# A change to a kernel

A Trainium2 kernel in raw Bass. Each change is traced through the code before it is run; then its result is given, and at the end why.

## The inputs

From the reference program:

~~~python
kernel_name = 'mk_xattn_ffn_d1_seqx_r4_6f6e0c'
~~~

The reference program's inputs, by name, type and shape:

~~~text
x: float32 [8, 512, 512]
ctx_512: float32 [8, 1601, 128]
L0_xattn_Wq: float32 [512, 512]
L0_xattn_Wkv_expand: float32 [1024, 128]
L0_xattn_Wout: float32 [512, 512]
L0_ffn_router_w: float32 [4096, 512]
L0_ffn_router_b: float32 [4096]
L0_ffn_expert_w: float32 [8, 512, 512]
L0_ffn_expert_b: float32 [8, 512]
~~~

## The kernel

This version passes the check below. Parts that the changes do not touch are left out, as marked.

~~~python
from contextlib import ExitStack
import concourse.bass as bass
from concourse import mybir
ALU = mybir.AluOpType
ACT = mybir.ActivationFunctionType
F32 = mybir.dt.float32
F32R = mybir.dt.float32r
BF16 = mybir.dt.bfloat16
AX_X = mybir.AxisListType.X
P = 128
B, S, H = 8, 512, 512
NH, HD = 16, 32
KC = H // P
QB = S // P
HC = P // HD
NE, O = 8, 512
NT = B * S // P
NB = B * KC
UNITS = QB * 2
LEAD = 2
AHEAD = 3
STACK = 3 * HD
SHIFT_ROWS = 2
# ... lines 24 to 28 left out
def build(nc, x, ctxT, wqT, wkvT, woT, routerT, router_b, expertT, expert_b, out):
    ctx = ExitStack()
    with ctx:
        def sem(name):
            return ctx.enter_context(nc.semaphore(name))
        size = {F32: 4, F32R: 4, BF16: 2}
        start = (nc.sbuf_base + 63) // 64 * 64
        class Place:
            def __init__(self, at):
                self.at = at
            def __call__(self, name, shape, dtype, at=None):
# ... lines 40 to 42 left out
                if at is None:
                    at = self.at
# ... lines 45 to 47 left out
        keep = Place(start)
        ident = keep("ident", [P, P], F32)
        c_all = keep("c_all", [P, NT, NE], F32)
# ... lines 51 to 56 stand in the diff
        eps = keep("eps", [P, 1], F32)
        zero = keep("zero", [P, 1], F32)
        turn = keep("turn", [P, 1], F32)
        att = Place(keep.at)
# ... lines 61 to 64 left out
        xt = att("xt", [P, QB, H], F32)
        xnT_h = att("xnT_h", [P, KC, S], F32R)
        xnT_l = att("xnT_l", [P, KC, S], F32R)
        ctx_raw = att("ctx_raw", [P, S], F32)
# ... lines 69 to 71 left out
        v_sb = att("v_sb", [P, QB, H], F32)
        qk = att("qk", [P, 4, S], F32R)
        QH, QL, KH, KL = range(4)
        qk_st = [att(f"qk_st{i}", [P, 2, HC, S], F32R) for i in range(KC)]
        pT_at = att.at
        pT = [att(f"pT{kb}", [P, HC, S - kb * P], F32) for kb in range(QB)]
        pT_end = att.at
# ... lines 79 to 94 stand in the diff
        wo_raw = raw("wo_raw", [P, KC, H], F32)
        ffn = Place(keep.at)
# ... lines 97 to 121 left out
        nbias = ffn("nbias", [P, 2], F32)
# ... lines 123 to 131 left out
        bias = Place(logits_at)
# ... lines 133 to 142 left out
        x1 = nc.dram_tensor("x1", [NT * P, H], F32, kind="Internal").ap()
        pairs = [ctx.enter_context(nc.psum_tensor(f"pair{i}", [P, 2, 512], F32)) for i in range(2)]
# ... lines 145 to 154 stand in the diff
        best_ps = taken_ps[2]
# ... lines 156 to 163 stand in the diff
            ew_hi ew_lo ew_lo_pool eb_in eb_hi eb_lo c_hi_ok xe_in ln3_st ln3_var ln3_rs en_ok eT_mm eT_hi eT_lo pad_z c_put cT_mm cT_ok cb_mm
            y_mm acc y_out
        """.split()
        names += [f"raw{e}_in" for e in range(NE)]
        s = {n: sem(n) for n in names}
        def some(value):
            return not isinstance(value, int) or value > 0
        POOL_LO = 3
        COUNTS = NE
        SUMS = NE - 1
        FIRSTS = (NE - 1) * 3
        FIRST_GROUPS = ((1, 2), (3, 4), (5, 6), (7,))
        FIRST_DONE = (0, 6, 6, 12, 12, 18, 18, 21)
        def f32(ap):
            return ap.bitcast(F32)
        def three(pe, dst, lh, ll, rh, rl, start, stop):
            pe.matmul(dst, lh, rh, start=start, stop=False)
            pe.matmul(dst, lh, rl, start=False, stop=False)
            return pe.matmul(dst, ll, rh, start=False, stop=stop)
        def target(c, v):
            k = v + LEAD
# ... lines 185 to 214 stand in the diff
            body(0, True, True, True)
            with eng.Fori(1, B - 2) as b:
                body(b, False, True, True)
            body(B - 2, False, True, False)
            body(B - 1, False, False, False)
            epilogue()
        block = ctx.enter_context(nc.Block())
        @block.sync
        def _(sp):
            sp.dma_start(xt[:], x[0:S, :].rearrange("(i p) h -> p i h", p=P)).then_inc(s["x_in"], 16)
            sp.dma_start(ctx_raw[:], ctxT[0:P, :]).then_inc(s["ctx_in"], 16)
# ... lines 226 to 264 stand in the diff
                        for e in range(early):
                            sp.dma_start(w_raw[:, e], r_v[:, e]).then_inc(s[f"raw{e}_in"], 16)
            def load_block(t, i, name):
                if some(t * 16):
# ... lines 269 to 276 stand in the diff
                sp.dma_start(bias_raw[0:NE, :], router_b).then_inc(s["bias_in"], 16)
                for e in range(early, NE):
                    sp.dma_start(w_raw[:, e], r_v[:, e]).then_inc(s[f"raw{e}_in"], 16)
                load_block(1, 1, "xb_in")
                sp.wait_ge(s["bias_zero"], 1)
                for k in range(BIAS_PARTS):
# ... lines 283 to 298 stand in the diff
                        sp.wait_ge(s["hT_mm"], t + i + 1)
# ... lines 300 to 326 left out
        def _(pe):
            def freed(task, k):
                for name in {"Q": ("q_hi", "q_lo"), "K": ("k_hi", "k_lo"), "V": ("v_ok",),
                             "LNT": ("xT_hi", "xT_lo"), "WO": ("x1_ok",)}[task]:
                    pe.wait_ge(s[name], k + 1)
            def norm_turn(g, i, bank):
                pe.wait_ge(s["xn_ok"], g + 1)
                for k in range(KC):
                    mm = pe.transpose(j_ps[bank][:, k * P:(k + 1) * P], xt[:, i, k * P:(k + 1) * P], ident[:])
                mm.then_inc(s["xT_mm"], 1)
# ... lines 337 to 345 left out
            def keys(c, b, bank):
                if c == 0:
                    pe.wait_ge(s["ctx_split"], (b + 1) * 2)
                cols = slice(c * P, (c + 1) * P)
                three(pe, j_ps[bank][:], wkv_h[:, cols], wkv_l[:, cols], ctx_h[:], ctx_l[:], True, True)\
                    .then_inc(s["k_mm"], 1)
            def values(kb):
                rows = slice(kb * P, (kb + 1) * P)
# ... lines 354 to 368 stand in the diff
                u = n * UNITS + v
                i, pair = block_of(v), v % 2
# ... lines 371 to 391 stand in the diff
                w = S - kb * P
                if v == 0:
                    pe.wait_ge(s["rows_in"], (n + 1) * (16 * SHIFT_ROWS))
                if some(u):
                    pe.wait_ge(s["exps"], u)
                for j in range(2):
                    hh = 2 * pair + j
# ... lines 399 to 401 left out
            def values_of(n, c, b, kb):
                pe.wait_ge(s["causal"], n * UNITS + 2 * kb + 2)
                pe.wait_ge(s["v_ok"], b * QB + kb + 1)
                if kb == 0:
                    if some(n):
# ... lines 407 to 420 stand in the diff
                    freed("LNT", i - 2)
                norm_turn(i, i, i % 2)
            pe.wait_ge(s["w_hi"], 1)
            pe.wait_ge(s["w_lo"], 1)
# ... lines 425 to 436 left out
            pe.wait_ge(s["const_mask"], 3)
            for v in range(UNITS):
                scores(0, 0, v)
            turn_maxima(0, 0)
# ... lines 441 to 448 stand in the diff
            pe.wait_ge(s["w_hi"], 3)
# ... lines 450 to 502 stand in the diff
                pe.wait_ge(s[ok], t + 1)
# ... lines 504 to 589 left out
        def _(act):
# ... lines 591 to 593 left out
            def turned_tokens(g, i, bank):
                act.wait_ge(s["xT_mm"], g + 1)
                act.activation(xnT_h[:, :, i * P:(i + 1) * P], j_ps[bank][:].rearrange("p (k q) -> p k q", k=KC), ACT.Copy)\
                    .then_inc(s["xT_hi"], 1)
            def hi_of(n, part, name, bank):
                act.wait_ge(s[name + "_mm"], n + 1)
                if some(n * (16 * STACK_DMAS)):
                    act.wait_ge(s["stacked0"], n * (16 * STACK_DMAS))
# ... lines 602 to 618 stand in the diff
            for i in range(1, QB):
                turned_tokens(i, i, i % 2)
            hi_of(0, KH, "k", 0)
            hi_of(0, QH, "q", 1)
# ... lines 623 to 660 stand in the diff
                    if e == 1:
                        hi_block(0, 0, "hT_mm", "lg_mm", "hT_hi")
            def hi_block(t, i, mm, used, hi):
                act.wait_ge(s[mm], t + 1)
# ... lines 665 to 702 left out
            def normed(t, i):
                act.wait_ge(s["ln2_nb"], t - 1)
                act.activation(xb[i][:], xb[i][:], ACT.Identity, scale=rstd[:, i:i + 1], bias=nbias[:, i:i + 1])\
                    .then_inc(s["hn_ok"], 1)
# ... lines 707 to 767 left out
        def _(dve):
# ... lines 769 to 776 left out
            def normed(g, slot, src, dst, name, ok):
                dve.wait_ge(s[name + "_rs"], (g + 1) * 2)
                dve.tensor_scalar(dst, src, moments[:, slot, 0:1], rstd[:, slot:slot + 1], ALU.subtract, ALU.mult)\
                    .then_inc(s[ok], 1)
            def lo_weight(k, dst, src, hi):
                dve.wait_ge(s["w_hi"], k + 1)
                dve.tensor_tensor(dst[:], src[:], f32(hi[:]), ALU.subtract).then_inc(s["w_lo"], 1)
            def block_statistics(b, i):
                if i == 0:
                    dve.wait_ge(s["x_in"], (b + 1) * 16)
                statistics(b * QB + i, i, xt[:, i, :], "ln")
                mean_variance(b * QB + i, i, "ln")
            def norm_block(i):
                normed(i, i, xt[:, i, :], xt[:, i, :], "ln", "xn_ok")
            def turned_tokens(g, i, bank):
                dve.wait_ge(s["xT_hi"], g + 1)
                cols = slice(i * P, (i + 1) * P)
                dve.tensor_tensor(xnT_l[:, :, cols], j_ps[bank][:].rearrange("p (k q) -> p k q", k=KC),
                                  f32(xnT_h[:, :, cols]), ALU.subtract).then_inc(s["xT_lo"], 1)
            def lo_of(n, part, name, bank):
                dve.wait_ge(s[name + "_hi"], n + 1)
                full, hi = j_ps[bank], f32(qk[:, part - 1])
                if name == "q":
                    dve.scalar_tensor_tensor(qk[:, part], full[:], SCALE, hi, ALU.mult, ALU.subtract)\
                        .then_inc(s["q_lo"], 1)
                else:
                    dve.tensor_tensor(qk[:, part], full[:], hi, ALU.subtract).then_inc(s["k_lo"], 1)
            def maxima(n, c, v):
# ... lines 805 to 809 left out
                at = 2 * pair * QB + i
                dve.tensor_reduce(nmax[:, c % 2, at:at + QB + 1:QB], s_ps[:, :, 0:(i + 1) * P], AX_X, ALU.max, negate=True)\
                    .then_inc(s["negmax"], 1)
            def lo_shift(n):
                dve.wait_ge(s["nm_hi"], n + 1)
                if some(n * (16 * SHIFT_ROWS)):
# ... lines 816 to 834 stand in the diff
            norm_block(1)
# ... lines 836 to 849 left out
            lo_shift(0)
# ... lines 851 to 888 stand in the diff
                norm2(0, 0)
                residual(B - 1, 0, 0)
# ... lines 891 to 914 left out
            def split_bias():
# ... lines 916 to 922 left out
                dve.tensor_copy(bias_parts[rows, 1, :], bias_rest[rows, :]).then_inc(s["bias_split"], 1)
                dve.wait_ge(s["bias_split"], 2)
# ... lines 925 to 931 stand in the diff
                at = t * STEPS
# ... lines 933 to 1074 left out
                    dve.tensor_tensor(xb[i][:], b_ps[:], xb[i][:], ALU.add).then_inc(s["acc"], 1)
# ... lines 1076 to 1109 left out
        def _(pool):
# ... lines 1111 to 1130 left out
                pool.tensor_tensor(ctx_h[:], ctx_raw[:], zero[:].broadcast_to([P, S]), ALU.add).then_inc(s["ctx_split"], 1)
                pool.wait_ge(s["ctx_split"], b * 2 + 1)
                pool.tensor_tensor(ctx_l[:], ctx_raw[:], f32(ctx_h[:]), ALU.subtract).then_inc(s["ctx_split"], 1)
            def constants():
                pool.tensor_tensor(ident_r[:], ident[:], zero[:].broadcast_to([P, P]), ALU.add).then_inc(s["const_mask"], 1)
                pool.tensor_tensor(mask_r[:], mask_raw[:], zero[:].broadcast_to([P, P]), ALU.add).then_inc(s["const_mask"], 1)
                rows = slice(STACK, STACK + SHIFT_ROWS)
                pool.wait_ge(s["const_mask"], 3)
                for k, st in enumerate(qk_st):
# ... lines 1140 to 1153 stand in the diff
                    pool.wait_ge(s[NORMED[name]], g + 1 - SLOTS[name])
                r = rstd[:, slot:slot + 1]
# ... lines 1156 to 1184 stand in the diff
                diag = pT[kb][:, pair:pair + 2, 0:P]
# ... lines 1186 to 1205 stand in the diff
            deviation(0, 0, "ln2")
# ... lines 1207 to 1219 left out
            deviation(1, 1, "ln2")
            with pool.Fori(0, NT // 2 - 1) as pair:
# ... lines 1222 to 1228 stand in the diff
                pool.tensor_tensor(w_l[:, e], w_raw[:, e], f32(w_h[:, e]), ALU.subtract)\
                    .then_inc(s["ew_lo_pool"], 1)
# ... lines 1231 to 1273 left out
~~~

## The check

Each version is built for the chip and then run in the instruction-level simulator with its race detector on. The run must end, and the outputs must be finite and agree with the reference within bounds. A version can fail by a data race, a semaphore race, a deadlock, NaN or inf, wrong values, a read of memory that it has not written, or a refusal by the build. The simulator fills memory that was never written with NaN and refuses most reads of bytes that still belong to an earlier tile. The race detector takes semaphore waits and drains, with what follows from them, as order. Queue order serves between TensorE's matmuls and transposes, except in the row-tile case below; on another engine it does not order a compute instruction's write after an earlier compute instruction's read, whatever the distance. It also counts as data races, when nothing orders them, two engines on one PSUM bank and 32-partition quadrant, reads included; two matmuls from different row tiles of one tiling mode into one bank and quadrant; and two Pool instructions in which different Q7 cores both read or both write the same 16 partitions, the cores being counted from each operand's start partition. A wait on an engine's compute instruction covers its earlier compute instructions. Most reads of SBUF or PSUM bytes last written under another tensor's name are refused, padding included.

## Change 1, to the kernel above

~~~diff
--- before.py
+++ after.py
@@ -51,6 +51,7 @@
         stats = keep("stats", [P, QB, 6], F32)
         moments = keep("moments", [P, QB, 2], F32)
         rstd = keep("rstd", [P, QB], F32)
+        nmean = keep("nmean", [P, QB], F32)
         minus_one = keep("minus_one", [P, 1], F32)
         half = keep("half", [P, 1], F32)
         minus_half = keep("minus_half", [P, 1], F32)
@@ -79,16 +80,17 @@
         nmax = att("nmax", [P, 2, HC * QB], F32)
         nm_h = att("nm_h", [P, P], F32R)
         nm_l = att("nm_l", [P, P], F32R)
-        mask_raw = att("mask_raw", [P, P], F32)
         ident_r = att("ident_r", [P, P], F32R)
         mask_r = att("mask_r", [P, P], F32R)
         ones = att("ones", [P, HD], F32)
-        o_sb = att("o_sb", [P, S], F32)
+        acc = att("acc", [P, HC, S - P], F32)
+        mask_raw = att("mask_raw", [P, P], F32, at=att.at - 4 * HC * (S - P))
+        o_sb = [att(f"o_sb{i}", [P, S], F32) for i in range(3)]
         oT_h = att("oT_h", [P, KC, S], F32R)
         oT_l = att("oT_l", [P, KC, S], F32R)
         wo_h = att("wo_h", [P, KC, H], F32R)
         wo_l = att("wo_l", [P, KC, H], F32R)
-        xr = att("xr", [P, QB, H], F32)
+        xr = att("xr", [P, 2, H], F32)
         raw = Place(pT_at)
         wq_raw = raw("wq_raw", [P, KC, H], F32)
         wkv_raw = raw("wkv_raw", [P, 2 * H], F32)
@@ -145,10 +147,10 @@
         ps = [ctx.enter_context(nc.psum_tensor(f"ps{i}", [P, 512], F32)) for i in range(4, 8)]
         s_ps = pairs[0]
         e_ps = pairs[1]
-        r_ps = pairs[0][0:HC * QB, 0, S - P:S]
         j_ps = ps[2:4]
         o_ps = ps[0]
         d_ps = ps[1]
+        r_ps = d_ps[0:HC * QB, 0:P]
         l_ps = [pairs[i // 2][:, i % 2, :] for i in range(4)]
         h_ps = ps[0]
         taken_ps = [ps[1][:], ps[2][:], ps[3][:]]
@@ -156,8 +158,8 @@
         c_ps = ps[2]
         b_ps = ps[1]
         names = """
-            const_z const_one const_mask wkv_in wq_in wo_in w_hi w_lo x_in ctx_in ln_st ln_var ln_rs ln_centred xn_ok xT_mm xT_hi xT_lo ctx_split q_mm q_hi q_lo
-            k_mm k_hi k_lo stacked0 stacked1 st_ones v_mm v_ok scores negmax turned nm_hi nm_lo rows_in shifted exps causal pv
+            const_z const_one const_mask wkv_in wq_in wo_in w_hi w_lo x_in ctx_in ln_st ln_var ln_rs ln_nm ln_nb xn_ok xT_mm xT_hi xT_lo ctx_split q_mm q_hi q_lo
+            k_mm k_hi k_lo stacked0 stacked1 st_ones v_mm v_ok scores negmax turned nm_hi nm_lo rows_in shifted exps causal added pv summed
             recips o_ok o_hi o_lo wo_mm x1_ok xr_in x1_out
             fw_hi fw_lo bias_in bias_zero bias_split bias_rest_ok bias_put sel_z sel_ok xb_in ln2_st ln2_var ln2_rs ln2_nm ln2_nb hn_ok
             hT_mm hT_hi hT_lo lg_mm lg_ok top best_ok gap_ok th_ok second_ok u_ok w2_ok count first_step c_sum c_half c_ok
@@ -185,30 +187,21 @@
             return 1 + k // UNITS, k % UNITS
         def block_of(v):
             return QB - 1 - v // 2
-        def fillers(c, v, first, last):
-            found = []
-            if v < KC and not (last and c > 0):
-                found.append(("Q", v))
-            if c == 0 and v < QB:
-                found.append(("V", v))
-            if v == 5 and not (last and c > 0):
-                found.append(("K", None))
-            if c == 1 and not first:
-                found.append(("WO", v))
-            return found
-        def openers(c, v, first, last):
-            found = []
-            if v == 1 and not (first and c == 0):
-                found.append(("PV", QB - 1))
-            if v == 6 and not (last and c == KC - 1):
-                found.append(("R", None))
-            if v in (4, 6, 7):
-                found.append(("PV", (4, 6, 7).index(v)))
-            if c == 0 and not last:
-                found += [("LNT", i) for i in {4: (0,), 6: (1,), 7: (2, 3)}.get(v, ())]
-            return found
-        def lnt_bank(i):
-            return 1 if i == QB - 1 else 0
+        TURN = 6
+        LAST = 7
+        QUERY = {0: 0, 2: 1, 3: 2, 4: 3}
+        KEY = 5
+        VALUE = {0: 0, 2: 1, 3: 2, 4: 3}
+        SUMMED = 1
+        TURNED = {6: (0, 1), 7: (2, 3)}
+        OUT_BUF = (0, 1, 2, 0)
+        DIVIDED = {1: (0, 176), 2: (176, 352), 3: (352, 512)}
+        SPLIT = {(0, 6): -1, (3, 0): 0, (3, 1): 1, (3, 6): 2}
+        ADDS = 2 * (QB - 1)
+        def key_bank(c):
+            return 1 if c in (1, 2) else 0
+        def out_block(c, v):
+            return 2 * (c - 1) + v // QB, v % QB
         SLOTS = {"ln": QB, "ln2": 2, "ln3": 2}
         NORMED = {"ln": "xn_ok", "ln2": "hn_ok", "ln3": "en_ok"}
         def over_batches(eng, body, epilogue):
@@ -226,39 +219,63 @@
             sp.dma_start(wkv_raw[:], wkvT).then_inc(s["wkv_in"], 16)
             sp.dma_start(wq_raw[:], wqT.rearrange("(c p) n -> p c n", p=P)).then_inc(s["wq_in"], 16)
             sp.dma_start(wo_raw[:], woT.rearrange("(c p) n -> p c n", p=P)).then_inc(s["wo_in"], 16)
-            def stack(n, c, stored=0):
+            def rows(n, c):
+                sp.wait_ge(s["nm_hi"], n + 1)
+                sp.wait_ge(s["nm_lo"], n + 1)
+                for k, part in enumerate((nm_h, nm_l)):
+                    row = slice(STACK + k, STACK + k + 1)
+                    sp.dma_start(f32(qk_st[c][row, 0].rearrange("p h (i q) -> p (h i) q", q=P)),
+                                 f32(part[0:HC * QB, :])).then_inc(s["rows_in"], 16)
+            def stack(n, c):
                 sp.wait_ge(s["k_hi"], n + 1)
                 sp.wait_ge(s["k_lo"], n + 1)
                 sp.wait_ge(s["q_hi"], n + 1)
                 sp.wait_ge(s["q_lo"], n + 1)
                 for pair in range(2):
-                    if pair == 1 and some(stored):
-                        sp.wait_ge(s["x1_out"], stored)
                     for g, (q, k) in enumerate(((QH, KH), (QL, KH), (QH, KL))):
                         for hh in (2 * pair, 2 * pair + 1):
                             sp.dma_start(f32(qk_st[c][g * HD:(g + 1) * HD, :, hh]),
                                          f32(qk[hh * HD:(hh + 1) * HD, q:k + 1:k - q]))\
                                 .then_inc(s[f"stacked{pair}"], 16)
             def tokens(ap, b):
-                return ap[bass.ds(b * S, S), :].rearrange("(i p) h -> p i h", p=P)
+                return ap[b * S:(b + 1) * S, :].rearrange("(i p) h -> p i h", p=P)
             def load_x(b):
                 sp.wait_ge(s["xT_mm"], b * QB)
                 sp.dma_start(xt[:], tokens(x, b)).then_inc(s["x_in"], 16)
+            def block(ap, b, i):
+                return ap[b * S + i * P:b * S + (i + 1) * P, :]
+            def load_residual(b, i):
+                if b * QB + i >= 2:
+                    sp.wait_ge(s["x1_out"], (b * QB + i - 1) * 16)
+                sp.dma_start(xr[:, i % 2, :], block(x, b, i)).then_inc(s["xr_in"], 16)
+            def store_sum(b, i):
+                sp.wait_ge(s["x1_ok"], b * QB + i + 1)
+                sp.dma_start(block(x1, b, i), xr[:, i % 2, :]).then_inc(s["x1_out"], 16)
             def body(b, first, more, further):
                 for c in range(KC):
                     n = b * KC + c
                     if c == 0 and more:
                         sp.wait_ge(s["ctx_split"], (b + 1) * 2)
-                        sp.dma_start(ctx_raw[:], ctxT[bass.ds((b + 1) * P, P), :]).then_inc(s["ctx_in"], 16)
-                    if c == 0 and not first:
-                        sp.dma_start(xr[:], tokens(x, b - 1)).then_inc(s["xr_in"], 16)
-                    if c == 1 and further:
+                        sp.dma_start(ctx_raw[:], ctxT[(b + 1) * P:(b + 2) * P, :]).then_inc(s["ctx_in"], 16)
+                    if not first:
+                        if c == 0:
+                            load_residual(b - 1, 0)
+                            load_residual(b - 1, 1)
+                        elif c == 1:
+                            store_sum(b - 1, 0)
+                            load_residual(b - 1, 2)
+                        elif c == 2:
+                            store_sum(b - 1, 1)
+                            load_residual(b - 1, 3)
+                            store_sum(b - 1, 2)
+                        else:
+                            store_sum(b - 1, 3)
+                    if more or c < KC - 1:
+                        rows(n + 1, (c + 1) % KC)
+                    if more or c == 0:
+                        stack(n + AHEAD, (c + AHEAD) % KC)
+                    if c == 0 and further:
                         load_x(b + 2)
-                    if c == 2 and not first:
-                        sp.wait_ge(s["x1_ok"], b * QB)
-                        sp.dma_start(tokens(x1, b - 1), xr[:]).then_inc(s["x1_out"], 16)
-                    if more or c == 0:
-                        stack(n + AHEAD, (c + AHEAD) % KC, b * 16 if c == 3 and not first else 0)
                     if not more and c == 1:
                         sp.wait_ge(s["q_mm"], NB)
                         sp.wait_ge(s["k_mm"], NB)
@@ -269,8 +286,8 @@
                     sp.wait_ge(s[name], t * 16)
                 sp.dma_start(xb[i][:], x1[bass.ds(t * P, P), :]).then_inc(s[name], 16)
             def epilogue():
-                sp.wait_ge(s["x1_out"], (B - 1) * 16)
-                sp.dma_start(xr[:], tokens(x, B - 1)).then_inc(s["xr_in"], 16)
+                load_residual(B - 1, 0)
+                load_residual(B - 1, 1)
                 sp.wait_ge(s["shifted"], NB * UNITS)
                 load_block(0, 0, "xb_in")
                 sp.wait_ge(s["pv"], NB * QB)
@@ -283,16 +300,21 @@
                     sp.wait_ge(s["bias_split"], k + 1)
                     sp.dma_start(bias_rows[k * NE:(k + 1) * NE, :], bias_parts[0:NE, k, :])\
                         .then_inc(s["bias_put"], 16)
-                sp.wait_ge(s["x1_ok"], B * QB)
-                sp.dma_start(tokens(x1, B - 1), xr[:]).then_inc(s["x1_out"], 16)
-                sp.wait_ge(s["x1_out"], B * 16)
+                for i in range(QB):
+                    store_sum(B - 1, i)
+                    if i < 2:
+                        load_residual(B - 1, i + 2)
+                sp.wait_ge(s["x1_out"], B * QB * 16)
             r_v = routerT.rearrange("(c p) e o -> p e c o", p=P)
             e_v = expertT.rearrange("(c p) e o -> p e c o", p=P)
             stack(0, 0)
             load_x(1)
             stack(1, 1)
+            rows(0, 0)
             stack(2, 2)
-            over_batches(sp, body, epilogue)
+            for b in range(B):
+                body(b, b == 0, b < B - 1, b < B - 2)
+            epilogue()
             def router_pair(t, more):
                 for i in range(2):
                     if more:
@@ -354,15 +376,13 @@
                 three(pe, j_ps[0][:], ctx_h[:, rows], ctx_l[:, rows], wkv_h[:, H:2 * H], wkv_l[:, H:2 * H],
                       True, True)\
                     .then_inc(s["v_mm"], 1)
-            def project_out(b, i, cs, bank):
+            def project_out(b, i, c, bank):
                 rows = slice(i * P, (i + 1) * P)
-                for c in cs:
-                    if i == 0 and c in (0, KC - 1):
-                        split = (b + 1) * KC - (c == 0)
-                        pe.wait_ge(s["o_hi"], split)
-                        pe.wait_ge(s["o_lo"], split)
-                    mm = three(pe, j_ps[bank][:], oT_h[:, c, rows], oT_l[:, c, rows], wo_h[:, c, :], wo_l[:, c, :],
-                               c == 0, c == KC - 1)
+                if i == 0:
+                    pe.wait_ge(s["o_hi"], b * KC + c + 1)
+                    pe.wait_ge(s["o_lo"], b * KC + c + 1)
+                mm = three(pe, j_ps[bank][:], oT_h[:, c, rows], oT_l[:, c, rows], wo_h[:, c, :], wo_l[:, c, :],
+                           c == 0, c == KC - 1)
                 if c == KC - 1:
                     mm.then_inc(s["wo_mm"], 1)
             def scores(n, c, v):
@@ -371,21 +391,20 @@
                 w = (i + 1) * P
                 if v < 2:
                     pe.wait_ge(s[f"stacked{pair}"], (n + 1) * (16 * STACK_DMAS))
-                if v == 0 and some(n):
-                    pe.wait_ge(s["nm_hi"], n)
-                    pe.wait_ge(s["nm_lo"], n)
                 if some(u):
                     pe.wait_ge(s["negmax"], u)
                 for j in range(2):
                     hh = 2 * pair + j
                     pe.matmul(s_ps[:, j, 0:w], qk_st[c][0:STACK, 0, hh, i * P:w], qk_st[c][0:STACK, 1, hh, 0:w],
                               start=True, stop=False)
+                for j in range(2):
                     mm = pe.matmul(s_ps[:, j, i * P:w], ident_r[:], mask_r[:], start=False, stop=True)
                 mm.then_inc(s["scores"], 1)
             def turn_maxima(n, c):
                 pe.wait_ge(s["negmax"], (n + 1) * UNITS)
-                pe.transpose(r_ps, nmax[:, c % 2, :], ident[:])\
-                    .then_inc(s["turned"], 1)
+                if some(n - 1):
+                    pe.wait_ge(s["o_ok"], n - 1)
+                pe.transpose(r_ps, nmax[:, c % 2, :], ident[:]).then_inc(s["turned"], 1)
             def shifted_scores(n, c, v):
                 u = n * UNITS + v
                 kb, pair = v // 2, v % 2
@@ -407,14 +426,29 @@
                         pe.wait_ge(s["o_ok"], n)
                 for hh in range(HC):
                     h = c * HC + hh
-                    pe.matmul(o_ps[hh * HD:(hh + 1) * HD, kb * P:S], v_sb[:, kb, h * HD:(h + 1) * HD],
-                              pT[kb][:, hh, :], start=(kb == 0), stop=(kb == QB - 1),
-                              tile_position=(0, hh * HD), skip_group_check=True)
+                    mm = pe.matmul(o_ps[hh * HD:(hh + 1) * HD, kb * P:S], v_sb[:, kb, h * HD:(h + 1) * HD],
+                                   pT[kb][:, hh, :], start=(kb == 0), stop=(kb == QB - 1),
+                                   tile_position=(0, hh * HD), skip_group_check=True)
+                if kb > 0:
+                    mm.then_inc(s["pv"], 1)
+            def first_sums(n, turned):
+                if turned:
+                    pe.wait_ge(s["nm_hi"], n + 2)
+                    pe.wait_ge(s["nm_lo"], n + 2)
                 for hh in range(HC):
-                    mm = pe.matmul(d_ps[hh * HD:(hh + 1) * HD, kb * P:S], ones[:], pT[kb][:, hh, :],
-                                   start=(kb == 0), stop=(kb == QB - 1), tile_position=(0, hh * HD),
-                                   skip_group_check=True)
+                    mm = pe.matmul(d_ps[hh * HD:(hh + 1) * HD, 0:P], ones[:], pT[0][:, hh, 0:P],
+                                   start=True, stop=True, tile_position=(0, hh * HD), skip_group_check=True)
                 mm.then_inc(s["pv"], 1)
+            def other_sums(n):
+                pe.wait_ge(s["added"], (n + 1) * ADDS)
+                for hh in range(HC):
+                    mm = pe.matmul(d_ps[hh * HD:(hh + 1) * HD, P:S], ones[:], acc[:, hh, :],
+                                   start=True, stop=True, tile_position=(0, hh * HD), skip_group_check=True)
+                mm.then_inc(s["summed"], 1)
+            def finish_group(n, c, b):
+                values_of(n, c, b, QB - 2)
+                values_of(n, c, b, QB - 1)
+                other_sums(n)
             pe.wait_ge(s["const_one"], 1)
             for i in range(QB):
                 if i >= 2:
@@ -441,8 +475,8 @@
             freed("Q", 1)
             for k in range(KC):
                 queries(2, 2, k)
-            freed("Q", 2)
-            keys(2, 0, 1)
+            freed("K", 1)
+            keys(2, 0, 0)
             for v in range(LEAD):
                 scores(1, 1, v)
             pe.wait_ge(s["st_ones"], KC)
@@ -450,53 +484,59 @@
             pe.wait_ge(s["w_lo"], 3)
             def body(b, first, more, further):
                 last = not more
-                held = [("K", 1) if first else None, ("K", b * KC + AHEAD - 1)]
+                held = [("K", b * KC + AHEAD - 1), ("Q", b * KC + AHEAD - 1)]
                 def take(bank, task, k):
-                    if held[bank] is not None:
-                        freed(*held[bank])
+                    freed(*held[bank])
                     held[bank] = (task, k)
                 for c in range(KC):
                     n = b * KC + c
+                    ahead = more or c == 0
+                    def project(v):
+                        i, chunk = out_block(c, v)
+                        if chunk == 0:
+                            take(0, "WO", (b - 1) * QB + i)
+                        project_out(b - 1, i, chunk, 0)
+                    def turn_tokens(i):
+                        take(i % 2, "LNT", (b + 1) * QB + i)
+                        norm_turn((b + 1) * QB + i, i, i % 2)
                     for v in range(UNITS):
-                        for task, k in openers(c, v, first, last):
-                            if task == "R":
-                                turn_maxima(n + 1, c + 1)
-                            elif task == "PV":
-                                if k == QB - 1:
-                                    values_of(n - 1, (c - 1) % KC, b if c else b - 1, k)
-                                else:
-                                    values_of(n, c, b, k)
-                            else:
-                                take(lnt_bank(k), "LNT", (b + 1) * QB + k)
-                                norm_turn((b + 1) * QB + k, k, lnt_bank(k))
+                        out = c in (1, 2) and not first
+                        if v == TURN and (more or c < KC - 1):
+                            turn_maxima(n + 1, c + 1)
                         shifted_scores(n, c, v)
+                        if c == 1 and v == 0 and out:
+                            project(v)
+                        if c == 0 and v in VALUE:
+                            take(0, "V", b * QB + VALUE[v])
+                            values(VALUE[v])
+                        if v in QUERY and ahead:
+                            if QUERY[v] == 0:
+                                take(1, "Q", n + AHEAD)
+                            queries(n + AHEAD, (c + AHEAD) % KC, QUERY[v])
+                        if v == SUMMED and not (first and c == 0):
+                            finish_group(n - 1, (c - 1) % KC, b if c else b - 1)
+                        if v == TURN:
+                            values_of(n, c, b, 0)
+                        if v == LAST:
+                            first_sums(n, more or c < KC - 1)
+                            values_of(n, c, b, 1)
+                        if c == 0 and more:
+                            for i in TURNED.get(v, ()):
+                                turn_tokens(i)
+                        if out and not (c == 1 and v == 0):
+                            project(v)
                         g, vv = target(c, v)
                         if more or c + g < KC:
                             scores(n + g, (c + g) % KC, vv)
-                        for task, k in fillers(c, v, first, last):
-                            if task == "Q":
-                                if k == 0:
-                                    take(1, "Q", n + AHEAD)
-                                queries(n + AHEAD, (c + AHEAD) % KC, k)
-                            elif task == "K":
-                                take(1, "K", n + AHEAD)
-                                keys((c + AHEAD) % KC, b if c == 0 else b + 1, 1)
-                            elif task == "V":
-                                take(0, "V", b * QB + k)
-                                values(k)
-                            else:
-                                i, part = k // 2, k % 2
-                                if part == 0:
-                                    take(0, "WO", (b - 1) * QB + i)
-                                project_out(b - 1, i, (2 * part, 2 * part + 1), 0)
-                        if c == 2 and v == 4 and held[0] is not None:
-                            freed(*held[0])
-                            held[0] = None
+                        if v == KEY and ahead:
+                            take(key_bank(c), "K", n + AHEAD)
+                            keys((c + AHEAD) % KC, b if c == 0 else b + 1, key_bank(c))
             def epilogue():
-                values_of(NB - 1, KC - 1, B - 1, QB - 1)
+                finish_group(NB - 1, KC - 1, B - 1)
                 for i in range(QB):
-                    freed(*(("WO", (B - 1) * QB - 1), ("K", NB - 1), ("WO", (B - 1) * QB), ("WO", (B - 1) * QB + 1))[i])
-                    project_out(B - 1, i, range(KC), i % 2)
+                    freed(*(("WO", (B - 1) * QB - 1), ("Q", NB - 1), ("WO", (B - 1) * QB), ("WO", (B - 1) * QB + 1))[i])
+                    for c in range(KC):
+                        project_out(B - 1, i, c, i % 2)
                     if i == 1:
                         turn_block(0, 0, xb[0], "hn_ok", "hT_mm", "hT_hi")
             def turn_block(t, i, src, ok, done, hi):
@@ -602,17 +642,20 @@
                     act.wait_ge(s["stacked1"], n * (16 * STACK_DMAS))
                 act.activation(qk[:, part], j_ps[bank][:], ACT.Copy, scale=SCALE if name == "q" else 1.0)\
                     .then_inc(s[name + "_hi"], 1)
-            def shift_rows(n, c):
+            def hi_shift(n):
                 act.wait_ge(s["turned"], n + 1)
                 if some(n * (16 * SHIFT_ROWS)):
                     act.wait_ge(s["rows_in"], n * (16 * SHIFT_ROWS))
-                rows = slice(0, HC * QB)
-                act.activation(nm_h[rows, :], r_ps, ACT.Copy).then_inc(s["nm_hi"], 1)
-                act.wait_ge(s["nm_hi"], n + 1)
-                act.wait_ge(s["nm_lo"], n + 1)
-                for k, part in enumerate((nm_h, nm_l)):
-                    row = slice(STACK + k, STACK + k + 1)
-                    act.dma_start(f32(qk_st[c][row, 0].rearrange("p h (i q) -> p (h i) q", q=P)), f32(part[rows, :])).then_inc(s["rows_in"], 16)
+                act.activation(nm_h[0:HC * QB, :], r_ps, ACT.Copy).then_inc(s["nm_hi"], 1)
+            def hi_outputs(n, c, b):
+                act.wait_ge(s["o_ok"], n + 1)
+                if some(b * QB):
+                    act.wait_ge(s["wo_mm"], b * QB)
+                act.activation(oT_h[:, c, :], o_sb[OUT_BUF[c]][:], ACT.Copy).then_inc(s["o_hi"], 1)
+            def norm_tokens(g, i):
+                act.wait_ge(s["ln_nb"], g + 1 - QB)
+                act.activation(xt[:, i, :], xt[:, i, :], ACT.Identity, scale=rstd[:, i:i + 1], bias=nmean[:, i:i + 1])\
+                    .then_inc(s["xn_ok"], 1)
             hi_weight(wkv_h, wkv_raw, "wkv_in")
             turned_tokens(0, 0, 0)
             hi_weight(wq_h, wq_raw, "wq_in")
@@ -623,38 +666,49 @@
             hi_weight(wo_h, wo_raw, "wo_in")
             hi_of(1, KH, "k", 0)
             hi_of(1, QH, "q", 1)
-            shift_rows(0, 0)
+            hi_shift(0)
             hi_of(2, QH, "q", 1)
-            hi_of(2, KH, "k", 1)
+            hi_of(2, KH, "k", 0)
+            for i in range(QB):
+                norm_tokens(QB + i, i)
             act.wait_ge(s["w_lo"], 3)
             def body(b, first, more, further):
                 last = not more
                 for c in range(KC):
                     n = b * KC + c
+                    ahead = more or c == 0
                     for v in range(UNITS):
                         u = n * UNITS + v
                         kb, pair = v // 2, 2 * (v % 2)
-                        for task, a in openers(c, v, first, last):
-                            if task == "R":
-                                shift_rows(n + 1, (c + 1) % KC)
-                            elif task == "LNT":
-                                turned_tokens((b + 1) * QB + a, a, lnt_bank(a))
+                        if v == TURN and (more or c < KC - 1):
+                            hi_shift(n + 1)
                         act.wait_ge(s["shifted"], u + 1)
                         if some(n):
                             act.wait_ge(s["pv"], (n - 1) * QB + kb + 1)
+                            act.wait_ge(s["added"], (n - 1) * ADDS + max(v - 1, v % 2 + 1))
                         act.activation(pT[kb][:, pair:pair + 2, :], e_ps[:, :, 0:S - kb * P], ACT.Exp, bias=zero[:])\
                             .then_inc(s["exps"], 1)
-                        for task, a in fillers(c, v, first, last):
-                            if task == "Q" and a == KC - 1:
-                                hi_of(n + AHEAD, QH, "q", 1)
-                            elif task == "K":
-                                hi_of(n + AHEAD, KH, "k", 1)
-                            elif task == "V":
-                                act.wait_ge(s["v_mm"], b * QB + a + 1)
-                                if some(b):
-                                    act.wait_ge(s["pv"], (b * KC - 1) * QB + a + 1)
-                                act.activation(v_sb[:, a, :], j_ps[0][:], ACT.Copy).then_inc(s["v_ok"], 1)
+                        if c == 0 and v in VALUE:
+                            kv = VALUE[v]
+                            act.wait_ge(s["v_mm"], b * QB + kv + 1)
+                            if some(b):
+                                act.wait_ge(s["pv"], (b * KC - 1) * QB + kv + 1)
+                            act.activation(v_sb[:, kv, :], j_ps[0][:], ACT.Copy).then_inc(s["v_ok"], 1)
+                        if QUERY.get(v) == KC - 1 and ahead:
+                            hi_of(n + AHEAD, QH, "q", 1)
+                        if c == 0 and more:
+                            for i in TURNED.get(v, ()):
+                                turned_tokens((b + 1) * QB + i, i, i % 2)
+                        if v == KEY and ahead:
+                            hi_of(n + AHEAD, KH, "k", key_bank(c))
+                        if (c, v) in SPLIT and not (first and c == 0):
+                            d = SPLIT[c, v]
+                            hi_outputs(n - c + d, d % KC, b if d >= 0 else b - 1)
+                        if c == 2 and v in (1, 2, 3, 4) and further:
+                            norm_tokens((b + 2) * QB + v - 1, v - 1)
             def epilogue():
+                hi_outputs(NB - 1, KC - 1, B - 1)
+                act.wait_ge(s["x1_out"], (B - 1) * QB * 16)
                 for e in range(NE):
                     act.wait_ge(s[f"raw{e}_in"], 16)
                     act.activation(w_h[:, e], w_raw[:, e], ACT.Copy).then_inc(s["fw_hi"], 1)
@@ -816,19 +870,25 @@
                     dve.wait_ge(s["rows_in"], n * (16 * SHIFT_ROWS))
                 rows = slice(0, HC * QB)
                 dve.tensor_tensor(nm_l[rows, :], r_ps, f32(nm_h[rows, :]), ALU.subtract).then_inc(s["nm_lo"], 1)
-            def reciprocals(n):
-                dve.wait_ge(s["pv"], (n + 1) * QB)
-                if some(n):
-                    dve.wait_ge(s["o_lo"], n)
-                dve.reciprocal(o_sb[:], d_ps[:]).then_inc(s["recips"], 1)
-            def scaled(n):
-                dve.wait_ge(s["recips"], n + 1)
-                dve.tensor_tensor(o_sb[:], o_ps[:], o_sb[:], ALU.mult).then_inc(s["o_ok"], 1)
+            def reciprocals(n, c, v):
+                if v == SUMMED:
+                    dve.wait_ge(s["summed"], n + 1)
+                    before = n - (0, 3, 3, 2)[c]
+                    if some(before):
+                        dve.wait_ge(s["o_lo"], before)
+                cols = slice(*DIVIDED[v])
+                dve.reciprocal(o_sb[OUT_BUF[c]][:, cols], d_ps[:, cols]).then_inc(s["recips"], 1)
+            def scaled(n, c):
+                dve.wait_ge(s["recips"], (n + 1) * len(DIVIDED))
+                o = o_sb[OUT_BUF[c]]
+                dve.tensor_tensor(o[:], o_ps[:], o[:], ALU.mult).then_inc(s["o_ok"], 1)
             def residual(b, i, bank):
                 if i == 0:
-                    dve.wait_ge(s["xr_in"], (b + 1) * 16)
+                    dve.wait_ge(s["xr_in"], (b * QB + 2) * 16)
+                if i >= 2:
+                    dve.wait_ge(s["xr_in"], (b * QB + i + 1) * 16)
                 dve.wait_ge(s["wo_mm"], b * QB + i + 1)
-                dve.tensor_tensor(xr[:, i, :], j_ps[bank][:], xr[:, i, :], ALU.add).then_inc(s["x1_ok"], 1)
+                dve.tensor_tensor(xr[:, i % 2, :], j_ps[bank][:], xr[:, i % 2, :], ALU.add).then_inc(s["x1_ok"], 1)
             for i in range(QB):
                 block_statistics(0, i)
             norm_block(0)
@@ -851,38 +911,40 @@
             for i in range(QB):
                 block_statistics(1, i)
             lo_of(2, QL, "q", 1)
-            lo_of(2, KL, "k", 1)
+            lo_of(2, KL, "k", 0)
             for v in range(LEAD):
                 maxima(1, 1, v)
             def body(b, first, more, further):
                 last = not more
                 for c in range(KC):
                     n = b * KC + c
+                    ahead = more or c == 0
                     for v in range(UNITS):
-                        for task, a in openers(c, v, first, last):
-                            if task == "R":
-                                lo_shift(n + 1)
-                            elif task == "LNT":
-                                turned_tokens((b + 1) * QB + a, a, lnt_bank(a))
+                        if v == TURN and (more or c < KC - 1):
+                            lo_shift(n + 1)
+                        if c == 0 and more:
+                            for i in TURNED.get(v, ()):
+                                turned_tokens((b + 1) * QB + i, i, i % 2)
+                        if c in (1, 2) and not first and v % QB == QB - 1:
+                            residual(b - 1, out_block(c, v)[0], 0)
                         g, vv = target(c, v)
                         if more or c + g < KC:
                             maxima(n + g, (c + g) % KC, vv)
-                        if v == 1 and not (first and c == 0):
-                            reciprocals(n - 1)
-                        if v == 2 and not (first and c == 0):
-                            scaled(n - 1)
-                        for task, a in fillers(c, v, first, last):
-                            if task == "Q" and a == KC - 1:
-                                lo_of(n + AHEAD, QL, "q", 1)
-                            elif task == "K":
-                                lo_of(n + AHEAD, KL, "k", 1)
-                            elif task == "WO" and a % 2 == 1:
-                                residual(b - 1, a // 2, 0)
-                        if c == 2 and v % 2 == 1 and further:
-                            block_statistics(b + 2, v // 2)
+                        if not (first and c == 0):
+                            if v in DIVIDED:
+                                reciprocals(n - 1, (c - 1) % KC, v)
+                            if v == 4:
+                                scaled(n - 1, (c - 1) % KC)
+                        if QUERY.get(v) == KC - 1 and ahead:
+                            lo_of(n + AHEAD, QL, "q", 1)
+                        if v == KEY and ahead:
+                            lo_of(n + AHEAD, KL, "k", key_bank(c))
+                        if c == 1 and v >= QB and further:
+                            block_statistics(b + 2, v - QB)
             def epilogue():
-                reciprocals(NB - 1)
-                scaled(NB - 1)
+                for v in DIVIDED:
+                    reciprocals(NB - 1, KC - 1, v)
+                scaled(NB - 1, KC - 1)
                 dve.memset(bias_rows[:], 0.0).then_inc(s["bias_zero"], 1)
                 stats2(0, 0)
                 mean_variance(0, 0, "ln2")
@@ -925,7 +987,7 @@
                 dve.tensor_tensor(bias_parts[rows, 2, :], bias_rest[rows, :], bias_parts[rows, 1, :], ALU.subtract)\
                     .then_inc(s["bias_split"], 1)
             over_batches(dve, body, epilogue)
-            dve.wait_ge(s["x1_out"], B * 16)
+            dve.wait_ge(s["x1_out"], B * QB * 16)
             STEPS = 6
             def top_two(t, i, best, taken, behind, ahead=False, between=lambda k: None):
                 lg = logits[i]
@@ -1140,14 +1202,10 @@
                     if some(k):
                         pool.wait_ge(s["st_ones"], k)
                     pool.memset(f32(st[rows, 1]), 1.0).then_inc(s["st_ones"], 1)
-            def split_outputs(n, c, b):
-                pool.wait_ge(s["o_ok"], n + 1)
-                if c == 0:
-                    if some(b * QB):
-                        pool.wait_ge(s["wo_mm"], b * QB)
-                pool.tensor_tensor(oT_h[:, c, :], o_sb[:], zero[:].broadcast_to([P, S]), ALU.add).then_inc(s["o_hi"], 1)
+            def lo_outputs(n, c):
                 pool.wait_ge(s["o_hi"], n + 1)
-                pool.tensor_tensor(oT_l[:, c, :], o_sb[:], f32(oT_h[:, c, :]), ALU.subtract).then_inc(s["o_lo"], 1)
+                pool.tensor_tensor(oT_l[:, c, :], o_sb[OUT_BUF[c]][:], f32(oT_h[:, c, :]), ALU.subtract)\
+                    .then_inc(s["o_lo"], 1)
             def deviation(g, slot, name):
                 pool.wait_ge(s[name + "_var"], g + 1)
                 if some(g + 1 - SLOTS[name]):
@@ -1156,29 +1214,36 @@
                 pool.tensor_tensor(r, moments[:, slot, 1:2], eps[:], ALU.add).then_inc(s[name + "_rs"], 1)
                 pool.wait_ge(s[name + "_rs"], g * 2 + 1)
                 pool.tensor_tensor(r, r, minus_half[:], ALU.pow).then_inc(s[name + "_rs"], 1)
-            def normed(g, slot, src, dst, name):
-                pool.wait_ge(s[name + "_rs"], (g + 1) * 2)
-                pool.tensor_tensor(dst, src, moments[:, slot, 0:1].broadcast_to([P, H]), ALU.subtract)\
-                    .then_inc(s[name + "_centred"], 1)
-                pool.wait_ge(s[name + "_centred"], g + 1 - QB)
-                pool.tensor_tensor(dst, dst, rstd[:, slot:slot + 1].broadcast_to([P, H]), ALU.mult)\
-                    .then_inc(s[NORMED[name]], 1)
-            def offset(t, i):
-                pool.wait_ge(s["ln2_rs"], (t + 1) * 2)
-                pool.tensor_tensor(nbias[:, i:i + 1], moments[:, i, 0:1], rstd[:, i:i + 1], ALU.mult)\
-                    .then_inc(s["ln2_nm"], 1)
-                pool.wait_ge(s["ln2_nm"], t - 1)
-                pool.tensor_tensor(nbias[:, i:i + 1], nbias[:, i:i + 1], minus_one[:], ALU.mult)\
-                    .then_inc(s["ln2_nb"], 1)
+            def offset(t, i, name, out):
+                pool.wait_ge(s[name + "_rs"], (t + 1) * 2)
+                pool.tensor_tensor(out[:, i:i + 1], moments[:, i, 0:1], rstd[:, i:i + 1], ALU.mult)\
+                    .then_inc(s[name + "_nm"], 1)
+                pool.wait_ge(s[name + "_nm"], t + 1 - SLOTS[name])
+                pool.tensor_tensor(out[:, i:i + 1], out[:, i:i + 1], minus_one[:], ALU.mult)\
+                    .then_inc(s[name + "_nb"], 1)
             split_context(0)
             for i in range(QB):
                 deviation(i, i, "ln")
             constants()
             pool.wait_ge(s["st_ones"], KC)
-            def norm_turned(b, i):
+            def scales(b, i):
                 g = b * QB + i
                 deviation(g, i, "ln")
-                normed(g, i, xt[:, i, :], xt[:, i, :], "ln")
+                offset(g, i, "ln", nmean)
+            def add(n, v):
+                kb, pair = v // 2, 2 * (v % 2)
+                at = n * ADDS + v - 2
+                heads = slice(pair, pair + 2)
+                if kb == 1:
+                    if some(n):
+                        pool.wait_ge(s["summed"], n)
+                    pool.tensor_tensor(acc[:, heads, :], pT[0][:, heads, P:S], pT[1][:, heads, :], ALU.add)\
+                        .then_inc(s["added"], 1)
+                else:
+                    pool.wait_ge(s["added"], at - 1)
+                    cols = slice((kb - 1) * P, S - P)
+                    pool.tensor_tensor(acc[:, heads, cols], acc[:, heads, cols], pT[kb][:, heads, :], ALU.add)\
+                        .then_inc(s["added"], 1)
             def hide_future(u, kb, v):
                 pool.wait_ge(s["exps"], u + 1)
                 pair = 2 * (v % 2)
@@ -1186,20 +1251,24 @@
                 pool.affine_select(out=diag, in_=diag, compare_op=ALU.is_ge, fill=0.0, base=0,
                                    pattern=[[0, 2], [1, P]], channel_multiplier=-1).then_inc(s["causal"], 1)
             for i in range(QB):
-                norm_turned(1, i)
+                scales(1, i)
             def body(b, first, more, further):
                 for c in range(KC):
                     n = b * KC + c
                     for v in range(UNITS):
                         hide_future(n * UNITS + v, v // 2, v)
+                        if v >= 2:
+                            pool.wait_ge(s["causal"], n * UNITS + v + 1)
+                            add(n, v)
                         if v == 0 and c == 1 and more:
                             split_context(b + 1)
-                        if v == (7 if c == 1 else 2) and not (first and c == 0):
-                            split_outputs(n - 1, (c - 1) % KC, b if c else b - 1)
-                        if further and (c, v) in ((2, 3), (2, 5), (2, 7), (3, 1)):
-                            norm_turned(b + 2, ((2, 3), (2, 5), (2, 7), (3, 1)).index((c, v)))
+                        if (c, v) in SPLIT and not (first and c == 0):
+                            d = SPLIT[c, v]
+                            lo_outputs(n - c + d, d % KC)
+                        if c == 1 and v >= QB and further:
+                            scales(b + 2, v - QB)
             def epilogue():
-                split_outputs(NB - 1, KC - 1, B - 1)
+                lo_outputs(NB - 1, KC - 1)
             for b in range(B):
                 body(b, b == 0, b < B - 1, b < B - 2)
             epilogue()
@@ -1222,7 +1291,7 @@
                 t = pair * 2
                 for i in range(2):
                     deviation(t + i + 2, i, "ln2")
-                    offset(t + i + 2, i)
+                    offset(t + i + 2, i, "ln2", nbias)
                     less_second(t + i, i)
             def lo_expert(e):
                 pool.wait_ge(s["ew_hi"], e + 1)
~~~

### Trace

1. Hunks in order.
 - SBUF: `nmean` is added; `acc` is added with `mask_raw` placed over it; `o_sb` goes from one buffer to three; `xr` goes from 4 blocks to 2.
 - PSUM: `r_ps` moves from pair 0 into `d_ps`.
 - Semaphores added: `ln_nm`, `ln_nb`, `added`, `summed`.
 - Schedule tables replace `fillers` and `openers`.
 - SP: `rows` moves here from ACT; `load_residual` and `store_sum` work per block on `xr_in` and `x1_out`; the batch loop is unrolled.
 - PE: `project_out` by chunk, `first_sums`, `other_sums`, `finish_group`, and new bank holders.
 - ACT: `hi_shift`, `hi_outputs`, `norm_tokens`.
 - DVE: reciprocals in three column pieces, `residual` on two slots.
 - Pool: `lo_outputs`, `offset` for ln, `add`.

2. Does `mask_raw` collide with `acc`? `acc` takes 4*4*384 = 6144 bytes per partition, so `at=att.at - 4 * HC * (S - P)` is its start. `constants()` reads `mask_raw` and then waits `const_mask` at 3, which covers that read. The first `acc` write, `add(0, 2)`, comes later and covers heads 0:2 and columns 0:384. Later reads touch only heads already written under the name `acc`. This closes. Net growth of the `att` list is about 5.6 KB; the base lies in omitted lines, so no total can be formed.

3. Is `r_ps` in the `d_ps` bank safe? `turn_maxima(m)` waits `o_ok` at m-1. In body n, m = n+1, so `scaled(n-1)` has finished, and all three reciprocals before it. ACT copies after `turned`, and DVE subtracts after `nm_hi`. `first_sums(n)` waits `nm_hi` and `nm_lo` at n+2. `other_sums` follows on the same engine, and DVE reads `d_ps` only after `summed`. At m = 1 nothing older was read. In the last group no turn happens, and `values_of(n, c, b, 0)` has waited `o_ok` at n. No two engines meet on this bank.

4. Do `first_sums` and `other_sums` spoil each other? They write columns 0:128 and 128:512, each with `start=True, stop=True`. The Trainium skill's PSUM page says that such a start clears bits and leaves data alone, and neither group accumulates. The sums are complete.

5. `pT` reuse. The exp at n, v=0 waits `added` at (n-1)*6+1, which is the add at v=2, Pool's last reader of those heads of `pT[0]`. v=1 gives 2, v=2 gives 1, v=3 gives 2, v=4 gives 3, v=7 gives 6. Each names the right add. PE readers: `pv` counts 1 at `first_sums` (covering the earlier kb=0 values), then 2, 3, 4 for kb=1..3, which matches `(n-1)*QB+kb+1`.

6. `acc` on Pool. For v=4, at = 6n+2 and the wait is 6n+1, the add at v=2 on the same heads. v=6 waits 6n+3. A new group waits `summed` at n before overwriting, and PE waits `(n+1)*ADDS`. Closed by counts.

7. `o_sb` buffers are 0, 1, 2, 0. For c=3 the wait is `o_lo` at n-2, meaning group n-3 (c=0) is split, done at (3,0). For c=0 it is n, meaning group n-1 is split, done at (0,6), before the reciprocal at c=1, v=1. c=1 and c=2 need group n-4, and n-3 names it. `o_lo` follows `o_hi`, so ACT's read is covered too.

8. The j banks. Bank 0 in c=0 holds V at v 0,2,3,4, K at 5, LNT 0 at 6 and LNT 2 at 7; c=1 and c=2 hold WO; c=3 holds K. Bank 1 holds Q from 0 to 4, then K in c=1,2. The carried holders are K and Q of `b*KC+2`, which equals (b-1)*4+3+3. In the epilogue, bank 1 is freed by Q of NB-1, produced in c=0 of the last batch. The residual of a WO block runs at v=3 or 7, before the next take. No clash and no cycle.

9. Is there a deadlock on SP? In c=1, `store_sum(b-1, 0)` needs the residual at c=1, v=3, and `rows` then needs v=6. In c=2, block 1's residual was at c=1, v=7, and block 2's is at c=2, v=3. Stack(n+3) needs K and Q of body n. All these lie ahead of their consumers. `load_x(b+2)` needs `xT_mm` from c=0, v=7, and statistics start at c=1, v=4. It proceeds.

10. `norm_tokens`: `ln_nb` counts from g=4, and `g+1-QB` agrees. `nmean` is rewritten only after `deviation` waits `xn_ok`. ACT's first `xn_ok` increment follows `load_x(1)`, which waits `xT_mm` at 4 and so DVE's four. Ordered.

11. `xr_in`, with batch 1 handling batch 0. Loads 0 and 1 are issued together, and `residual(0)` waits 2*16 = 32, both of them. At c=1, store 0 goes out, then load 2 after `x1_out` at 16. At c=2, `store_sum(0, 1)` waits `x1_ok` at 2 and load 3 waits `x1_out` at 32. `residual(2)` waits `xr_in` at 48. Is load 2 known complete before load 3 is issued? The waits between them on SP are `nm_hi`, `nm_lo`, the q and k semaphores, `x1_ok` at 2 and `x1_out` at 32. Residual 1 has no wait on load 2, and the first wait for load 2 is `residual(2)` itself. Both loads can therefore be in flight, and 48 can be reached from 32 by some of load 2's increments and some of load 3's.

12. Could one queue save this? The Trainium skill's DMA page says completion is not FIFO per issuing engine, and that two DMAs in flight on one semaphore can pass a wait before the earlier has landed. The addition may then read slot 0 before load 2 has filled it. The kernel's `raw{e}_in` gives each concurrent load its own semaphore, and `stack` is chained through `hi_of`'s wait.

13. `x1_out` has the same shape. Store 2 (c=2) and store 3 (c=3) have no completion wait between them. The next `load_residual(1, 0)` waits (4-1)*16 = 48, which increments of store 3 can help to meet while store 2 still reads slot 0. The epilogue repeats the `xr_in` case with load 2 and load 3.

14. Weighing: the matmul, PSUM, `acc` and output-buffer chains close. The open places are the wait on `xr_in` at 48 and the one on `x1_out` at 48, both meetable by increments of two unordered DMAs. The data hazard on `xr` is a consequence of these same waits, so the report is expected to be about the semaphore. The remaining doubt is whether the detector takes one queue's DMAs as ordered. Forecast: a semaphore race.

Verdict before the run: it fails with a semaphore race (chance of passing: 22 in 100).

### Result

The version failed with a semaphore race.

~~~text
SemaphoreRace: SP (I-939) waits for semaphore $150 x1_out >= 432, which can be met by SP (I-931) (incremented it to 432) and also by SP (I-937) (incremented it to 448): on hardware the wait may pass after either.
~~~

## Trying a fix

Step 13 found this. I-939 is `load_residual(7, 0)` in SP's epilogue, waiting for 27*16 = 432 on `x1_out`; I-931 and I-937 store blocks 2 and 3 of batch 6. Waiting for both stores closes it; step 12's `xr_in` pair gets a wait between its loads.

~~~diff
--- before.py
+++ after.py
@@ -247,5 +247,7 @@
             def load_residual(b, i):
                 if b * QB + i >= 2:
-                    sp.wait_ge(s["x1_out"], (b * QB + i - 1) * 16)
+                    sp.wait_ge(s["x1_out"], (b * QB + max(i - 1, 0)) * 16)
+                if i == QB - 1:
+                    sp.wait_ge(s["xr_in"], (b * QB + i) * 16)
                 sp.dma_start(xr[:, i % 2, :], block(x, b, i)).then_inc(s["xr_in"], 16)
             def store_sum(b, i):
~~~

The first load of a batch now waits for all b*QB earlier stores, so 448 counts both increments and no uncounted store is in flight. Before load 3, SP waits until load 2 has landed. Both waits name DMAs already issued, so no cycle arises and no space changes. The remaining risk is a second fault in the epilogue, where left-out lines place the feed-forward tensors over the attention ones. Chance of passing: 77 in 100.

The patched version passed the check.

The pass confirms that waiting for every earlier store removes the race on `x1_out`; the patched version was not run on a chip. The patch cures it and keeps the change, giving up the overlap of a batch's first load with the previous batch's last store. The `xr_in` wait was not tested alone and may be more order than needed. The forecast's worry about the epilogue rested on left-out lines.

## Why change 1 failed

The deciding rule is in the message and on the Trainium skill's DMA page: completion is not FIFO per issuing engine, and a count shared by two in-flight DMAs does not name the one that has landed. Before the change each batch had one store, and before the next store SP waited for it, in `stack` at `b * 16` in c=3 or in the epilogue at `(B - 1) * 16`. The early wait leaves the load that refills slot 0 without a semaphore that orders it after the store that reads slot 0. Both DMAs are on SP's queue, and within one ring a later packet's write comes after an earlier packet's read. On a chip the load could therefore overwrite bytes that the store has yet to read only where their packets go to different engines; such a case was not run.

The trace in hindsight. The forecast was right. Step 13 decided it, though its example, 48, is not the value reported. Likely that is because in earlier batches SP's `stack` in c=3 waits for `k_hi`. ACT produces it after waiting for `stacked0` DMAs that SP issued after store 2, and a DMA's increment lands only after earlier writes on its engine. The last batch issues no such `stack`.

Steps 11 and 12, the last sentence of step 13 and step 14, where it counts `xr_in` at 48 as open, overlook the same rule for `xr_in`: load 3 waits for `x1_out` at 32, which counts store 1, issued after load 2. So load 2 has likely landed already. No run tested this alone.

Step 8 is incomplete at "then K in c=1,2": bank 1 also takes LNT 1 and 3 in c=0, at v=6 and 7. Step 3 is loose at "At m = 1 nothing older was read": ACT and DVE had read `r_ps` for group 0. Those reads are covered, because `shifted_scores(0, 0, 0)` waits for `rows_in` at 32 before the second turn, and `rows` issues those DMAs after `nm_hi` and `nm_lo`.

Step 2 left the SBUF total open, and the build accepted it. Step 14's doubt is settled for the two stores named: sharing one queue did not order them. The pass of the patched version supports the closings of steps 3 to 7, 9 and 10 in the simulator.

To carry over. When a change turns one whole transfer into per-block DMAs over rotating slots, list for each wait on their semaphore the increments that it does not count. If one of them is ordered neither after the wait nor after the increments that the wait counts, and the waiting engine does not already know the counted DMAs complete, the count does not name the DMA that owns the slot.
